# A change to a kernel

A Trainium2 kernel in raw Bass. Each change is traced through the code before it is run; then its result is given, and at the end why.

## The inputs

The reference program's inputs, by name, type and shape:

~~~text
x: float32 [8, 128, 512]
ctx_4096: float32 [8, 128, 512]
L0_attn_Wqkv: float32 [512, 384]
L0_attn_bqkv: float32 [384]
L0_attn_Wo: float32 [128, 512]
L0_attn_bo: float32 [512]
L0_ffn_W: float32 [512, 512]
L0_ffn_b: float32 [512]
L0_ffn_A: float32 [64, 512]
L0_ffn_B: float32 [512, 64]
L0_ffn_gate_w: float32 [4, 512]
L0_ffn_gate_b: float32 [4]
L1_attn_wq: float32 [512, 4096]
L1_attn_wk: float32 [512, 1024]
L1_attn_wv: float32 [512, 1024]
L1_attn_wo: float32 [4096, 512]
L1_xattn_Wq: float32 [512, 4096]
L1_xattn_bq: float32 [4096]
L1_xattn_Wkv: float32 [512, 2048]
L1_xattn_bkv: float32 [2048]
L1_xattn_Wo: float32 [4096, 512]
L1_xattn_bo: float32 [512]
L1_ffn_gate_w: float32 [8, 512]
L1_ffn_lora_A: float32 [8, 64, 512]
L1_ffn_lora_B: float32 [8, 512, 64]
~~~

## The kernel

This version passes the check below. Parts that the changes do not touch are left out, as marked.

~~~python
from contextlib import ExitStack
import concourse.bass as bass
from concourse import mybir
F32 = mybir.dt.float32
F32R = mybir.dt.float32r
U32 = mybir.dt.uint32
ALU = mybir.AluOpType
ACT = mybir.ActivationFunctionType
AX = mybir.AxisListType
P = 128
B = 8
D = 512
NC = D // P
TOK = B * P
HALF = TOK // 2
HB = B // 2
HD = 128
GROUPS = 8
REP = 4
TILES = 2 + REP
WT = TILES * D
WO = NC * D
NT, NO = WT // D, WO // D
# ... lines 24 to 28 left out
LR, NE0 = 64, 4
NE = 8
# ... lines 31 to 33 left out
C_ID, C_COS, C_SIN, C_CAUSAL, C_BLOCK, C_GROUP, C_SEG, C_IOTA, C_POW = 0, 128, 256, 384, 512, 640, 648, 712, 720
# ... lines 35 to 37 left out
def build(nc, x_in, ctx_in, w_tile, w_out, biases, consts, rows, out):
    with ExitStack() as stack:
        def sb(name, shape, dt=F32):
            return stack.enter_context(nc.sbuf_tensor(name, shape, dt))
        def sem(name):
            return stack.enter_context(nc.semaphore(name))
        x = sb("x", [P, B, D])
        xTh, xTl = sb("xTh", [P, NC, TOK], F32R), sb("xTl", [P, NC, TOK], F32R)
        cTh, cTl = sb("cTh", [P, NC, TOK], F32R), sb("cTl", [P, NC, TOK], F32R)
        raw = sb("raw", [P, RING, D])
        wth, wtl = sb("wth", [P, WT], F32R), sb("wtl", [P, WT], F32R)
# ... lines 49 to 52 left out
        VT = sb("VT", [P, 2, HALF])
        Vh, Vl = sb("Vh", [P, B, HD], F32R), sb("Vl", [P, B, HD], F32R)
        prob = sb("prob", [P, 2, D])
# ... lines 56 to 61 left out
        row = sb("row", [P, D + NE])
# ... lines 63 to 71 left out
        rden = sb("rden", [P, 2, NC, XH])
        logit, below = sb("logit", [P, HB, NE]), sb("below", [P, HB, NE])
        first, second = sb("first", [P, HB, NE]), sb("second", [P, HB, NE])
        weight = sb("weight", [P, 2, HB, NE])
        best = sb("best", [P, 6, HB])
        keep = sb("keep", [P, HB, LR])
        ps = stack.enter_context(nc.psum_tensor("ps", [P, 8, D], F32))
        pA = [ps[:, 0, :], ps[:, 1, :]]
        pS = [ps[:, 2, :], ps[:, 3, :]]
        pT = [ps[:, 4, :], ps[:, 5, :]]
        pO, pY = ps[:, 6, :], ps[:, 7, :]
        ident = cst[:, C_ID:C_ID + P]
# ... lines 84 to 122 left out
        def split_tile_hi(act, s, k, used=None):
            p = (k + NO) % RING
            act.wait_ge(raw_in[p], s * 32 + (32 if k == NT - 1 else 16))
            if used is not None:
                act.wait_ge(*used)
            act.activation(wth[:, k * D:(k + 1) * D], raw[:, p, :], ACT.Copy).then_inc(t_hi, 1)
        def split_tile_lo(pool, s, k):
            c = slice(k * D, (k + 1) * D)
            pool.wait_ge(t_hi, s * NT + k + 1)
            pool.tensor_tensor(wtl[:, c], raw[:, (k + NO) % RING, :], wth[:, c].bitcast(F32), ALU.subtract)\
                .then_inc(t_lo, 1)
        def split_out_hi(act, s, k):
# ... lines 135 to 137 left out
            act.activation(woh[:, k * D:(k + 1) * D], raw[:, k, :], ACT.Copy).then_inc(o_hi, 1)
        def split_out_lo(eng, s, k):
            c = slice(k * D, (k + 1) * D)
            eng.wait_ge(o_hi, s * NO + k + 1)
            eng.tensor_tensor(wol[:, c], raw[:, k, :], woh[:, c].bitcast(F32), ALU.subtract).then_inc(o_lo, 1)
        def mm3(pe, o, wh, wl, xh, xl, first, last, before=None):
            mm = pe.matmul(o, wl, xh, start=first, stop=False)
            if before is not None:
                mm.then_inc(before, 1)
            pe.matmul(o, wh, xl, start=False, stop=False)
            return pe.matmul(o, wh, xh, start=False, stop=last)
        def wt_tile(w, c, t):
            return w[:, t * D + c * P:t * D + (c + 1) * P]
        def tile_product(pe, o, t, half, src_h, src_l, before=None):
            cols = slice(half * HALF, (half + 1) * HALF)
            for c in range(NC):
                mm = mm3(pe, o, wt_tile(wth, c, t), wt_tile(wtl, c, t), src_h[:, c, cols], src_l[:, c, cols],
                         c == 0, c == NC - 1, before if c == 0 else None)
            return mm
        def turn_pe(pe, k, b, before=None):
            if k == 0:
                pe.wait_ge(x_loaded[b], 16)
            else:
                pe.wait_ge(normed, NORMS[k - 1] + b + 1)
            if b >= 2:
                pe.wait_ge(xt_lo, TURNS[k] + b - 1)
            for c in range(NC):
                t = pe.transpose(pA[b % 2][:, c * P:(c + 1) * P], x[:, b, c * P:(c + 1) * P], ident)
                if c == 0 and before is not None:
                    t.then_inc(before, 1)
            t.then_inc(xt_turned, 1)
        def turn_act(act, k, b):
            act.wait_ge(xt_turned, TURNS[k] + b + 1)
            act.activation(xTh[:, :, b * P:(b + 1) * P], four(pA[b % 2]), ACT.Copy).then_inc(xt_hi, 1)
        def turn_dve(dve, k, b):
            dve.wait_ge(xt_hi, TURNS[k] + b + 1)
            dve.tensor_tensor(xTl[:, :, b * P:(b + 1) * P], four(pA[b % 2]),
                              xTh[:, :, b * P:(b + 1) * P].bitcast(F32), ALU.subtract).then_inc(xt_lo, 1)
        def residual_bias(pool, k, b, loads):
            if b == 0:
                pool.wait_ge(row_in, 16 * loads)
            pool.wait_ge(xt_turned, TURNS[k] + b + 1)
            pool.tensor_tensor(x[:, b, :], x[:, b, :], row[:, 0:D], ALU.add).then_inc(res_ready, 1)
        def norm_stats(dve, k, b, summed=None):
            if summed is None:
# ... lines 183 to 186 left out
            if b % HB == HB - 1:
                h = slice(b - HB + 1, b + 1)
                dve.wait_ge(mv_ready, NORMS[k] + b + 1)
                dve.tensor_scalar(vare[:, h], mv[:, h, 1], EPS, None, ALU.add).then_inc(var_ready, 1)
        def norm_pow(pool, k, half):
            h = slice(half * HB, (half + 1) * HB)
            pool.wait_ge(var_ready, HALVES[k] + half + 1)
            pool.tensor_tensor(rstd[:, h], vare[:, h], cst[:, C_POW:C_POW + HB], ALU.pow).then_inc(rstd_ready, 1)
        def norm_apply(dve, k, half):
            dve.wait_ge(rstd_ready, HALVES[k] + half + 1)
            for b in range(half * HB, (half + 1) * HB):
                dve.tensor_scalar(x[:, b, :], x[:, b, :], mv[:, b, 0:1], rstd[:, b:b + 1], ALU.subtract, ALU.mult)\
                    .then_inc(normed, 1)
        class Softmax:
            def __init__(self, name):
# ... lines 202 to 205 left out
                self.exp = sem(name + "_exp")
                self.recip = sem(name + "_recip")
                self.prob = sem(name + "_prob")
        def soft_max(dve, sf, u, n, mask, s_free=None):
            dve.wait_ge(sf.scores, u + 1)
            src = four(pS[n])
            if mask:
                dve.tensor_tensor(four(sm[:, n, :]), src, causal, ALU.add).then_inc(sf.masked, 1)
# ... lines 214 to 218 left out
        def soft_exp(act, sf, u, n, mask):
            act.wait_ge(sf.bias, u + 1)
            for h in range(4):
                src = (sm[:, n, :] if mask else pS[n])[:, h * P:(h + 1) * P]
                a = act.activation(prob[:, n, h * P:(h + 1) * P], src, ACT.Exp, bias=nbias[:, n, h:h + 1],
                                   scale=SCALE, accum_out=esum[:, n, h:h + 1])
            a.then_inc(sf.exp, 1)
        def soft_recip(dve, sf, u, n):
            dve.wait_ge(sf.exp, u + 1)
            dve.reciprocal(rsum[:, n, :], esum[:, n, :]).then_inc(sf.recip, 1)
        def soft_norm(pool, sf, u, n):
            pool.wait_ge(sf.recip, u + 1)
            pool.tensor_tensor(four(prob[:, n, :]), four(prob[:, n, :]),
                               rsum[:, n, :].unsqueeze(2).to_broadcast([P, 4, P]), ALU.mult).then_inc(sf.prob, 1)
        l0 = Softmax("l0")
        a_ready, a_free = sem("l0_tile_ready"), sem("l0_tile_copied")
        l0_vturned, l0_vcopied = sem("l0_vturned"), sem("l0_vcopied")
        l0_pturned, l0_pcopied = sem("l0_pturned"), sem("l0_pcopied")
        l0_o, l0_ohi, l0_olo, l0_y = sem("l0_o"), sem("l0_ohi"), sem("l0_olo"), sem("l0_y")
# ... lines 238 to 250 stand in the diff
            return cst[:, c:c + n].unsqueeze(1).to_broadcast([P, HB, n])
        def halves_of(bufs, half, rows=P):
            return bufs[2 * half][0:rows, :], bufs[2 * half + 1][0:rows, :]
        down_bufs = [PTh, PTl, OTh, OTl]
        def e_gates(pe, half):
# ... lines 256 to 269 stand in the diff
                pe.wait_ge(e_hw, b - 1)
            xc = slice(b * P, (b + 1) * P)
            for c in range(NC):
                w = slice(c * D, (c + 1) * D)
                mm = mm3(pe, pS[b % 2], xTh[:, c, xc], xTl[:, c, xc], wth[:, w], wtl[:, w], c == 0, c == NC - 1,
                         o_used if b == 1 and c == 0 else None)
            mm.then_inc(e_up, 1)
        def e_exps(act, half):
            act.wait_ge(e_diff, half + 1)
            act.activation(logit[:, :, :], logit[:, :, :], ACT.Exp).then_inc(e_exp, 1)
# ... lines 280 to 286 stand in the diff
                dve.tensor_tensor(below[:, :, :], src, cast4(top, NE), ALU.is_lt).then_inc(e_step, 1)
                dve.wait_ge(e_step, n + 2)
                dve.scalar_tensor_tensor(below[:, :, :], below[:, :, :], float(NE), of_all(C_IOTA, NE),
                                         ALU.mult, ALU.add).then_inc(e_step, 1)
                dve.wait_ge(e_step, n + 3)
                dve.tensor_reduce(index, below[:, :, :], AX.X, ALU.min).then_inc(e_step, 1)
# ... lines 293 to 299 stand in the diff
            dve.wait_ge(e_exp, half + 1)
            first_best(s0 + 1, lg, first[:, :, :], best[:, 1, :], best[:, 2, :])
            dve.scalar_tensor_tensor(second[:, :, :], first[:, :, :], -4.0, lg, ALU.mult, ALU.add)\
                .then_inc(e_step, 1)
            dve.wait_ge(e_step, s0 + 7)
            first_best(s0 + 7, second[:, :, :], second[:, :, :], best[:, 3, :], best[:, 4, :])
            dve.tensor_tensor(best[:, 5, :], best[:, 1, :], best[:, 3, :], ALU.add).then_inc(e_step, 1)
            dve.tensor_tensor(first[:, :, :], first[:, :, :], second[:, :, :], ALU.add).then_inc(e_step, 1)
            dve.wait_ge(e_step, s0 + 14)
            dve.reciprocal(best[:, 5, :], best[:, 5, :]).then_inc(e_scale, 1)
            dve.tensor_tensor(lg, lg, first[:, :, :], ALU.mult).then_inc(e_scale, 1)
            dve.wait_ge(e_scale, 3 * half + 2)
            dve.tensor_tensor(weight[:, half, :, :], lg, cast4(best[:, 5, :], NE), ALU.mult).then_inc(e_scale, 1)
        class Grouped:
            def __init__(self, name, slot, k, cross):
                self.slot, self.k, self.cross = slot, k, cross
                self.soft = Softmax(name)
                self.tile_ready = sem(name + "_tile_ready")
                self.rope_m = None if cross else sem(name + "_rope_m")
                self.tile_done = sem(name + "_tile_done")
                self.vt = None if cross else sem(name + "_vt")
# ... lines 321 to 326 left out
        xattn = Grouped("gx", SLOT_XATTN, 4, True)
# ... lines 328 to 336 left out
        def tile_dst(t, half):
            c = slice(half * HALF, (half + 1) * HALF)
            return KT[:, c] if t == K_TILE else VT[:, half, :] if t == V_TILE else qT[:, t - 1, c]
        def tile_evacuated(g, i, j):
            if g.cross:
                return g.tile_done, i * TILES_OF + NT + j + 1
# ... lines 343 to 345 left out
        def pe_first_tile(pe, g, k):
            pe.wait_ge(t_lo, g.slot * NT + k + 1)
            if k == (1 if g.cross else 0):
                pe.wait_ge(xt_lo, TURNS[g.k] + HB)
            if k >= 2:
                pe.wait_ge(g.tile_done if g.cross else g.rope_m, k - 1)
            sh, sl = (cTh, cTl) if g.cross and k in (K_TILE, V_TILE) else (xTh, xTl)
            tile_product(pe, pA[k % 2], k, 0, sh, sl).then_inc(g.tile_ready, 1)
        def pe_first(pe, g, tiles):
            for k in tiles:
                pe_first_tile(pe, g, k)
        def pe_second_turns(pe, k, g=None):
            if g is not None and g.cross:
                pe.wait_ge(g.tile_done, NT)
            elif g is not None:
                pe.wait_ge(g.rope_m, NT - 1)
                pe.wait_ge(g.vt, 1)
            for b in range(HB, B):
                turn_pe(pe, k, b)
        def g_pe(pe, g, i, last, nxt):
            sf = g.soft
            def tile(j):
# ... lines 368 to 374 left out
                sh, sl = (cTh, cTl) if g.cross and t in (K_TILE, V_TILE) else (xTh, xTl)
                tile_product(pe, pA[j % 2], t, half, sh, sl).then_inc(g.tile_ready, 1)
            def tiles(n):
                for j in STEP_TILES[n]:
                    if not (last and j >= NT):
                        tile(j)
            def turn(n, src):
                for j in range(4):
                    t = pe.transpose(pT[n % 2][:, j * P:(j + 1) * P], src[:, j * P:(j + 1) * P], ident)
                t.then_inc(g.turned, 1)
            def turn_v(half):
                pe.wait_ge(*tile_evacuated(g, i, V_TILE - NT + half * NT)
                           if half or g.cross else (g.vt, i * 2 + 1))
                turn(V1_USE if half else 0, VT[:, half, :])
            def turn_p(b):
                pe.wait_ge(sf.prob, i * B + b + 1)
                turn(use(b), prob[:, b % 2, :])
            def scores(b):
                if g.cross:
                    pe.wait_ge(g.tile_done, i * TILES_OF + (NT if b >= HB else 0) + NT - 1)
                else:
                    pe.wait_ge(g.tile_done, i * NR + (NR if b >= HB else NR // 2))
                for h in range(REP):
                    mm = pe.matmul(pS[b % 2][:, h * P:(h + 1) * P], qT[:, h, b * P:(b + 1) * P],
                                   KT[:, b * P:(b + 1) * P], start=True, stop=True)
                    if b == 0 and h == 0:
                        mm.then_inc(o_used, 1)
                mm.then_inc(sf.scores, 1)
            def values(b):
                n = V1_USE if b == HB else use(b)
                pe.wait_ge(g.t_lo, i * NU + n + 1)
                mm3(pe, pO, Vh[:, b, :], Vl[:, b, :], PTh[:, :], PTl[:, :], True, True).then_inc(g.o, 1)
            def project(b):
# ... lines 408 to 411 left out
                for h in range(REP):
                    c = slice(h * P, (h + 1) * P)
                    w = slice(h * D, (h + 1) * D)
                    mm = mm3(pe, pY, OTh[:, c], OTl[:, c], woh[:, w], wol[:, w], h == 0, h == REP - 1)
                mm.then_inc(g.y, 1)
# ... lines 417 to 424 left out
            for b in range(1, B):
# ... lines 426 to 429 left out
                    turn_v(1)
                if b < B - 1:
                    tiles(b)
# ... lines 433 to 462 stand in the diff
            if g.cross:
                act.activation(tile_dst(t, half), bank, ACT.Identity, bias=bias).then_inc(g.tile_done, 1)
            else:
                act.activation(tile_dst(t, half), bank, ACT.Copy).then_inc(g.vt, 1)
        def act_first(act, g, tiles):
            for k in tiles:
                if g.cross or k == V_TILE:
                    c = g.slot * 8 + k
                    act_evacuate(act, g, k, 0, pA[k % 2], k + 1, tbias[:, c:c + 1])
        def g_act(act, g, i, last, nxt):
            sf = g.soft
            def evacuate(j):
                t = j % NT
                if (last and j >= NT) or not (g.cross or t == V_TILE):
                    return
                c = i * 8 + ((g.slot + j // NT) * 8 + t)
                act_evacuate(act, g, t, 0 if j >= NT else 1, pA[j % 2], i * TILES_OF + (NT + j + 1),
                             tbias[:, bass.ds(c, 1)])
            def split_high(n, o):
                act.wait_ge(g.turned, i * NU + n + 1)
                act.activation(o, four(pT[n % 2]), ACT.Copy).then_inc(g.t_hi, 1)
            def split_v(half):
                split_high(V1_USE if half else 0, Vh[:, half * HB:(half + 1) * HB, :])
            def exps(b):
# ... lines 487 to 490 left out
                for h in range(REP):
                    c = slice(h * P, (h + 1) * P)
                    src = pS[n][:, c] if g.cross else sm[:, n, c]
                    a = act.activation(prob[:, n, c], src, ACT.Exp, bias=nbias[:, n, h:h + 1],
                                       scale=SCALE, accum_out=esum[:, n, h:h + 1])
                a.then_inc(sf.exp, 1)
# ... lines 497 to 503 left out
            evacuate(0)
            exps(1)
            split_v(0)
            evacuate(1)
            out_chunks([2, 3])
            split_high(use(0), four(PTh[:, :]))
            evacuate(2)
            next_tile(0)
            for b in range(B):
                if b:
# ... lines 514 to 516 left out
                    if b < B - 1:
                        exps(b + 1)
                        for j in STEP_TILES[b]:
                            evacuate(j)
                        if b < NT:
# ... lines 522 to 541 stand in the diff
            n = r % 2
            dve.wait_ge(g.tile_ready, ready)
            if added_before is not None:
                dve.wait_ge(g.tile_done, added_before)
            dve.tensor_tensor(four(m1[:, n, :]), four(bank), cosT, ALU.mult)
            for a in range(2):
                s, d = slice((1 - a) * 64, (2 - a) * 64), slice(a * 64, a * 64 + 64)
                sn = cst[s, C_SIN:C_SIN + P].unsqueeze(1).to_broadcast([64, HB, P])
                op = dve.tensor_tensor(four(m2[d, n, :]), four(bank[s, :]), sn, ALU.mult)
            op.then_inc(g.rope_m, 1)
        def dve_first(dve, g, tiles):
            for k in tiles:
                if not g.cross and k != V_TILE:
                    dve_rope(dve, g, pA[k % 2], k + 1, k, k - 1 if k >= 2 else None)
        def g_dve(dve, g, i, last, nxt):
            sf = g.soft
            def rope(j):
                if not (last and j >= NT) and not g.cross and j % NT != V_TILE:
                    r = rope_index(j)
                    dve_rope(dve, g, pA[j % 2], i * TILES_OF + (NT + j + 1), r, i * NR + (r - 1))
            def split_low(n, o, hi):
                dve.wait_ge(g.t_hi, i * NU + n + 1)
                dve.tensor_tensor(o, four(pT[n % 2]), hi.bitcast(F32), ALU.subtract).then_inc(g.t_lo, 1)
            def split_v(half):
                h = slice(half * HB, (half + 1) * HB)
# ... lines 567 to 572 left out
            def add(b):
                dve.wait_ge(g.y, i * B + b + 1)
                if g.cross:
                    dve.wait_ge(res_ready, BIASES[g.k] + b + 1)
                dve.tensor_tensor(x[:, b, :], pY, x[:, b, :], ALU.add).then_inc(g.y_added, 1)
                if last:
                    dve.wait_ge(g.y_added, (GROUPS - 1) * B + b + 2)
                    norm_stats(dve, g.k, b, True)
            def maxima(b):
# ... lines 582 to 584 left out
                if not g.cross:
                    dve.tensor_tensor(four(sm[:, n, :]), src, causal, ALU.add).then_inc(sf.masked, 1)
# ... lines 587 to 591 left out
            def recip(b):
                dve.wait_ge(sf.exp, i * B + b + 1)
# ... lines 594 to 597 left out
            def turns(bs):
                for b in bs:
                    turn_dve(dve, nxt[0], b)
# ... lines 601 to 611 left out
            for b in range(1, B):
# ... lines 613 to 617 left out
                    split_v(1)
                if b < B - 1:
                    recip(b + 1)
# ... lines 621 to 637 stand in the diff
        def pool_rope(pool, g, t, half, r, value):
            pool.wait_ge(g.rope_m, value)
            pool.tensor_tensor(tile_dst(t, half), m1[:, r % 2, :], m2[:, r % 2, :], ALU.add).then_inc(g.tile_done, 1)
        def pool_first(pool, g, tiles):
            for k in tiles:
                if not g.cross and k != V_TILE:
                    pool_rope(pool, g, k, 0, k, k + 1)
        def g_pool(pool, g, i, last, nxt):
            sf = g.soft
            def rope(j):
                if not (last and j >= NT) and not g.cross and j % NT != V_TILE:
                    r = rope_index(j)
                    pool_rope(pool, g, j % NT, 0 if j >= NT else 1, r, i * NR + (r + 1))
            def norm(b):
                n = b % 2
                pool.wait_ge(sf.recip, i * B + b + 1)
                pool.tensor_tensor(four(prob[:, n, :]), four(prob[:, n, :]),
                                   rsum[:, n, :].unsqueeze(2).to_broadcast([P, 4, P]), ALU.mult).then_inc(sf.prob, 1)
# ... lines 656 to 661 left out
            for b in range(1, B):
                if b < B - 1:
                    norm(b + 1)
                for j in STEP_TILES[b]:
                    rope(j)
                if b < NT:
# ... lines 668 to 676 stand in the diff
            with eng.Fori(0, GROUPS - 1) as i:
                one(eng, g, i, False, None)
            one(eng, g, GROUPS - 1, True, nxt)
# ... lines 680 to 682 left out
        def _(sp):
# ... lines 684 to 696 left out
            sp.dma_start(row[:, D:D + NE], rows[R_GATE:R_GATE + NE].partition_broadcast(P)).then_inc(row_in, 16)
# ... lines 698 to 706 left out
        def _(pe):
            pe.wait_ge(const_in, 16)
            def ctx_turn(b):
# ... lines 710 to 712 left out
                for c in range(NC):
                    cc = slice(c * P, (c + 1) * P)
                    pe.transpose(pT[b % 2][:, cc], prob[:, b % 2, cc], ident)
                    t = pe.transpose(pS[b % 2][:, cc], ctx_raw[:, b, cc], ident)
                t.then_inc(c_turned, 1)
            def ctx_kv(b):
# ... lines 719 to 721 left out
                for c in range(NC):
                    cc = slice(c * P, (c + 1) * P)
                    mm = pe.matmul(pO[:, 0:P], sm[:, b % 2, cc], m1[:, b % 2, cc], start=(c == 0), stop=(c == NC - 1))
                mm.then_inc(c_kv, 1)
# ... lines 726 to 730 left out
            for b in range(B):
                turn_pe(pe, 0, b)
            pe.wait_ge(t_lo, NT)
            pe.wait_ge(c_kvm, B)
            def l0_vturn(half):
                pe.wait_ge(a_free, half * 3 + 2)
                for j in range(4):
                    t = pe.transpose(pT[half][:, j * P:(j + 1) * P], VT[:, half, j * P:(j + 1) * P], ident)
                t.then_inc(l0_vturned, 1)
            for j, (t, half) in enumerate(L0_TILES):
# ... lines 741 to 743 left out
                tile_product(pe, pA[j % 2], t, half, xTh, xTl).then_inc(a_ready, 1)
# ... lines 745 to 747 left out
            for half in range(2):
                for j in range(4):
                    b = half * HB + j
                    mm = pe.matmul(pS[half][:, j * P:(j + 1) * P], qT[:, 0, b * P:(b + 1) * P],
                                   KT[:, b * P:(b + 1) * P], start=True, stop=True)
                    if b == 0:
                        mm.then_inc(t_used, 1)
                mm.then_inc(l0.scores, 1)
            pe.wait_ge(o_lo, NO)
            for half in range(2):
                pe.wait_ge(l0.prob, half + 1)
                pe.wait_ge(l0_vcopied, half + 1)
                for j in range(4):
                    t = pe.transpose(pT[half][:, j * P:(j + 1) * P], prob[:, half, j * P:(j + 1) * P], ident)
                t.then_inc(l0_pturned, 1)
            for half in range(2):
# ... lines 764 to 766 left out
                for j in range(4):
                    c = slice(j * P, (j + 1) * P)
                    mm = pe.matmul(pO[:, c], m1[:, half, c], sm[:, half, c], start=True, stop=True)
                mm.then_inc(l0_o, 1)
                pe.wait_ge(l0_olo, half + 1)
                for j in range(4):
                    b = half * HB + j
                    c = slice(j * P, (j + 1) * P)
                    if b >= 2:
                        pe.wait_ge(added, ADDS[0] + b - 1)
                    mm3(pe, pA[b % 2], OTh[:, c], OTl[:, c], woh[:, 0:D], wol[:, 0:D], True, True).then_inc(l0_y, 1)
            def x2_product(b):
# ... lines 779 to 782 left out
                for c in range(NC):
                    o = ps[:, pair + c // 2, (c % 2) * (P + XH):(c % 2 + 1) * (P + XH)]
                    mm = pe.matmul(o, prob[:, b % 2, c * P:(c + 1) * P], kvm[:, b, :], start=True, stop=True)
                    if b == 0 and c == 0:
                        mm.then_inc(o_used, 1)
                mm.then_inc(x2_num, 1)
            def x2_turn(b):
# ... lines 790 to 792 left out
                for c in range(NC):
                    t = pe.transpose(ps[:, 6 + b % 2, c * P:(c + 1) * P], m2[:, b % 2, c * P:(c + 1) * P], ident)
# ... lines 795 to 799 left out
            for b in range(HB):
                turn_pe(pe, 2, b)
            x2_turn(B - 1)
            UP = [pS[0], pS[1], pO, pY]
            pe.wait_ge(t_lo, 2 * NT)
# ... lines 805 to 818 stand in the diff
                    pe.wait_ge(added, ADDS[2] + b - 3)
                xc = slice(b * P, (b + 1) * P)
                for c in range(NC):
                    w = slice(c * D, (c + 1) * D)
                    mm3(pe, UP[b % 4], xTh[:, c, xc], xTl[:, c, xc], woh[:, w], wol[:, w], c == 0, False)
            def f_turn(half):
                pe.wait_ge(f_hm, half + 1)
                for j in range(HB):
                    t = pe.transpose(pT[half][0:LR, j * P:(j + 1) * P], m1[:, half, j * LR:(j + 1) * LR], ident)
                t.then_inc(f_turned, 1)
            def f_down(b):
                pe.wait_ge(f_lo, b // HB + 1)
                c, w = slice((b % HB) * P, (b % HB + 1) * P), slice(V_TILE * D, (V_TILE + 1) * D)
                th, tl = halves_of(down_bufs, b // HB, LR)
# ... lines 833 to 847 stand in the diff
                f_down(b)
            pe_first(pe, attn, range(NT))
            pe_second_turns(pe, attn.k, attn)
            grouped(pe, g_pe, attn, (xattn.k, xattn))
            grouped(pe, g_pe, xattn, (5, None))
            def e_turn(b):
                pe.wait_ge(e_hw, b + 1)
                if b >= 2:
                    pe.wait_ge(e_lo, b - 1)
                for c in range(NC):
                    t = pe.transpose(pT[b % 2][:, c * P:(c + 1) * P], m1[:, b % 2, c * P:(c + 1) * P], ident)
                t.then_inc(e_turned, 1)
            def e_down(b):
                pe.wait_ge(e_lo, b + 1)
                if b >= 2:
                    pe.wait_ge(added, ADDS[5] + b - 1)
                th, tl = halves_of(down_bufs, b % 2)
                for c in range(NC):
# ... lines 866 to 881 stand in the diff
        @block.scalar
        def _(act):
            def ctx_exp(b):
# ... lines 885 to 887 left out
                act.activation(prob[:, b % 2, :], ctx_raw[:, b, :], ACT.Exp, bias=cmax[:, b:b + 1],
                               accum_out=csum[:, b:b + 1]).then_inc(c_exp, 1)
            ctx_exp(0)
            for b in range(B):
# ... lines 892 to 896 left out
                act.activation(sm[:, b % 2, :], pT[b % 2], ACT.Copy)
                act.activation(cTh[:, :, b * P:(b + 1) * P], four(pS[b % 2]), ACT.Copy).then_inc(c_act, 1)
# ... lines 899 to 903 left out
            for b in range(B):
                turn_act(act, 0, b)
            for j, (t, half) in enumerate(L0_TILES):
                act.wait_ge(a_ready, j + 1)
                act.activation(tile_dst(t, half), pA[j % 2], ACT.Identity, bias=tbias[:, t:t + 1]).then_inc(a_free, 1)
                if t == 1:
                    act.wait_ge(l0_vturned, half + 1)
                    act.activation(m1[:, half, :], pT[half], ACT.Copy).then_inc(l0_vcopied, 1)
# ... lines 912 to 915 left out
            for half in range(2):
                act.wait_ge(l0_pturned, half + 1)
                act.activation(sm[:, half, :], pT[half], ACT.Copy).then_inc(l0_pcopied, 1)
            for half in range(2):
# ... lines 920 to 922 left out
                act.activation(OTh[:, :], pO, ACT.Copy).then_inc(l0_ohi, 1)
            act.wait_ge(res_ready, BIASES[0] + B)
            act.dma_start(row[:, 0:D], rows[R_B1:R_B1 + D].partition_broadcast(P)).then_inc(row_in, 16)
            for b in range(B):
                act.wait_ge(normed, NORMS[0] + b + 1)
                if b >= 2:
                    act.wait_ge(x2_num, b - 1)
# ... lines 930 to 941 stand in the diff
            act.wait_ge(res_ready, BIASES[2] + B)
            act.dma_start(row[:, 0:D], rows[R_BO5:R_BO5 + D].partition_broadcast(P)).then_inc(row_in, 16)
            for b in range(HB):
                turn_act(act, attn.k, b)
            split_tile_hi(act, SLOT_ATTN, NT - 1, (f_y, B))
            act_first(act, attn, range(NT))
            for b in range(HB, B):
                turn_act(act, attn.k, b)
            grouped(act, g_act, attn, (xattn.k, xattn))
# ... lines 951 to 962 stand in the diff
        def _(dve):
            dve.wait_ge(const_in, 16)
            for b in range(B):
                op = dve.tensor_copy(kvm[:, b, P:P + XH], cst[:, C_GROUP:C_GROUP + XH])
# ... lines 967 to 990 left out
            for b in range(B):
                turn_dve(dve, 0, b)
# ... lines 993 to 996 left out
            for half in range(2):
                dve.wait_ge(l0_ohi, half + 1)
                dve.tensor_tensor(OTl[:, :], pO, OTh[:, :].bitcast(F32), ALU.subtract).then_inc(l0_olo, 1)
                for j in range(HB):
# ... lines 1001 to 1003 left out
                    dve.tensor_tensor(x[:, b, :], pA[b % 2], x[:, b, :], ALU.add).then_inc(added, 1)
                    norm_stats(dve, 0, b)
                if half:
                    norm_apply(dve, 0, 0)
            norm_apply(dve, 0, 1)
# ... lines 1009 to 1023 left out
            for b in range(B):
                if b < B - 1:
                    x2_divide(b + 1)
                if b == B - 1:
                    for c in range(HB):
                        turn_dve(dve, 2, c)
                dve.wait_ge(x2_turned, b + 1)
                dve.tensor_tensor(x[:, b, :], ps[:, 6 + b % 2, :], x[:, b, :], ALU.add).then_inc(added, 1)
                norm_stats(dve, 1, b)
                if b == 5:
                    norm_apply(dve, 1, 0)
            dve.wait_ge(row_in, 32)
            def f_choose(half):
                s0 = 6 * half
# ... lines 1038 to 1044 stand in the diff
                dve.wait_ge(f_step, s0 + 1)
                dve.tensor_reduce(top, lg, AX.X, ALU.max).then_inc(f_step, 1)
                dve.wait_ge(f_step, s0 + 2)
                dve.tensor_tensor(bl, lg, cast4(top, NE0), ALU.is_lt).then_inc(f_step, 1)
                dve.wait_ge(f_step, s0 + 3)
                dve.scalar_tensor_tensor(bl, bl, float(NE), of_all(C_IOTA, NE0), ALU.mult, ALU.add).then_inc(f_step, 1)
# ... lines 1051 to 1053 left out
                dve.tensor_tensor(keep[:, :, :], of_all(C_SEG, LR), cast4(index, LR), ALU.is_le).then_inc(f_step, 1)
                dve.wait_ge(f_step, s0 + 6)
                dve.tensor_tensor(m1[:, half, 0:HB * LR].rearrange("p (j r) -> p j r", j=HB), keep[:, :, :],
                                  four_seqs[:, :, 0:LR], ALU.mult).then_inc(f_hm, 1)
            f_choose(0)
            norm_apply(dve, 1, 1)
            for b in range(HB, B):
                turn_dve(dve, 2, b)
            for b in range(B):
                if b % HB == 0:
# ... lines 1064 to 1070 stand in the diff
                        turn_dve(dve, attn.k, c)
                dve.wait_ge(f_y, b + 1)
                dve.wait_ge(res_ready, BIASES[2] + b + 1)
                dve.tensor_tensor(x[:, b, :], [pS[0], pS[1], pO, pY][b % 4], x[:, b, :], ALU.add).then_inc(added, 1)
                norm_stats(dve, 2, b)
                if b == 5:
                    norm_apply(dve, 2, 0)
            dve_first(dve, attn, range(2))
            norm_apply(dve, 2, 1)
            dve_first(dve, attn, range(2, NT))
            for b in range(HB, B):
                turn_dve(dve, attn.k, b)
            for g in (attn, xattn):
                dve.sem_inc(g.y_added, 1)
            grouped(dve, g_dve, attn, (xattn.k, xattn))
            grouped(dve, g_dve, xattn, (5, None))
            def e_weigh(b):
                dve.wait_ge(e_up, b + 1)
                if b % HB == 0:
                    dve.wait_ge(e_scale, 3 * (b // HB) + 3)
                if b >= 2:
                    dve.wait_ge(e_turned, b - 1)
                dve.tensor_tensor(m1[:, b % 2, :].rearrange("p (e r) -> p e r", e=NE),
# ... lines 1094 to 1117 stand in the diff
        def _(pool):
            pool.wait_ge(const_in, 16)
            for k in range(NT):
# ... lines 1121 to 1123 left out
            for b in range(B):
                residual_bias(pool, 0, b, 2)
# ... lines 1126 to 1135 left out
            for b in range(B):
                residual_bias(pool, 2, b, 3)
            for k in range(NT - 1):
                split_tile_lo(pool, SLOT_ATTN, k)
            norm_pow(pool, 2, 0)
            norm_pow(pool, 2, 1)
# ... lines 1142 to 1148 stand in the diff
                split_out_lo(pool, SLOT_MOE, k)
            norm_pow(pool, 5, 0)
            norm_pow(pool, 5, 1)
def constants():
# ... lines 1153 to 1169 left out
    c[:, C_SEG:C_SEG + LR] = np.searchsorted([8, 16, 32, 64], np.arange(LR), side="right")
    c[:, C_IOTA:C_IOTA + NE] = np.arange(NE)
# ... lines 1172 to 1175 left out
def layout(a):
# ... lines 1177 to 1188 left out
    first = wt[1, 0].reshape(P, NC, P)
    first[:, :, :LR] = chunks(a["L0_ffn_A"].T)
    first[:, :, LR:LR + NE0] = chunks(a["L0_ffn_gate_w"].T)
    wt[1, V_TILE, :LR] = a["L0_ffn_B"].T
# ... lines 1193 to 1210 left out
    wt[s, :NC] = a["L1_ffn_lora_A"].reshape(D, D).T.reshape(NC, P, D)
    wt[s, NC].reshape(P, NC, P)[:, :, :NE] = chunks(a["L1_ffn_gate_w"].T)
# ... lines 1213 to 1217 left out
    rows[R_GATE:R_GATE + NE0] = a["L0_ffn_gate_b"]
# ... lines 1219 to 1231 left out
~~~

## The check

Each version is built for the chip and then run in the instruction-level simulator with its race detector on. The run must end, and the outputs must be finite and agree with the reference within bounds. A version can fail by a data race, a semaphore race, a deadlock, NaN or inf, wrong values, a read of memory that it has not written, or a refusal by the build. The simulator fills memory that was never written with NaN and refuses most reads of bytes that still belong to an earlier tile.

## Change 1, to the kernel above

~~~diff
--- before.py
+++ after.py
@@ -238,13 +238,27 @@
         L0_TILES = [(t, half) for half in range(2) for t in (K_TILE, V_TILE, 1)]
         x2_exp, x2_num, x2_rden = sem("x2_exp"), sem("x2_num"), sem("x2_rden")
         x2_mul, x2_turned = sem("x2_mul"), sem("x2_turned")
-        f_ah, f_hm = sem("f_ah"), sem("f_hm")
+        f_ah, f_acopied, f_aturned, f_hm = (sem("f_" + n) for n in ("ah", "acopied", "aturned", "hm"))
         f_step = sem("f_step")
         f_turned, f_hi, f_lo, f_y = (sem("f_" + n) for n in ("turned", "hi", "lo", "y"))
-        e_gate, e_up, e_diff, e_exp, e_hw = (sem("e_" + n) for n in ("gate", "up", "diff", "exp", "hw"))
+        e_gate, e_gcopied, e_gturned = sem("e_gate"), sem("e_gcopied"), sem("e_gturned")
+        e_up, e_diff, e_exp, e_hw = (sem("e_" + n) for n in ("up", "diff", "exp", "hw"))
+        GATE_BANK = [pT[0], pA[0]]
         e_step = sem("e_step")
         e_scale = sem("e_scale")
         e_turned, e_hi, e_lo, e_y = (sem("e_" + n) for n in ("turned", "hi", "lo", "y"))
+        def narrow_product(pe, bank, half, w0, n):
+            xc = slice(half * HALF, (half + 1) * HALF)
+            for c in range(NC):
+                w = slice(w0 + c * P, w0 + c * P + n)
+                mm = mm3(pe, bank[0:n, :], wth[:, w], wtl[:, w], xTh[:, c, xc], xTl[:, c, xc], c == 0, c == NC - 1)
+            return mm
+        def narrow_turn(pe, bank, half, n):
+            for j in range(HB):
+                t = pe.transpose(bank[:, j * P:j * P + n], prob[0:n, half, j * P:(j + 1) * P], ident[0:n, 0:n])
+            return t
+        def narrow_copy(act, bank, half, n):
+            return act.activation(prob[0:n, half, :], bank[0:n, :], ACT.Copy)
         def cast4(ap, n):
             return ap.unsqueeze(2).to_broadcast([P, HB, n])
         def of_all(c, n):
@@ -256,14 +270,13 @@
             pe.wait_ge(xt_lo, TURNS[5] + (half + 1) * HB)
             if half == 0:
                 pe.wait_ge(t_lo, SLOTS * NT)
-            for j in range(HB):
-                b = half * HB + j
-                xc = slice(b * P, (b + 1) * P)
-                o = (pA if half else pT)[0][:, j * NE:(j + 1) * NE]
-                for c in range(NC):
-                    w = slice(NC * D + c * P, NC * D + c * P + NE)
-                    mm = mm3(pe, o, xTh[:, c, xc], xTl[:, c, xc], wth[:, w], wtl[:, w], c == 0, c == NC - 1)
-            mm.then_inc(e_gate, 1)
+            narrow_product(pe, GATE_BANK[half], half, NC * D, NE).then_inc(e_gate, 1)
+        def e_gates_turn(pe, half):
+            pe.wait_ge(e_gcopied, half + 1)
+            narrow_turn(pe, GATE_BANK[half], half, NE).then_inc(e_gturned, 1)
+        def e_gates_copy(act, half):
+            act.wait_ge(e_gate, half + 1)
+            narrow_copy(act, GATE_BANK[half], half, NE).then_inc(e_gcopied, 1)
         def e_hidden(pe, b):
             pe.wait_ge(xt_lo, TURNS[5] + b + 1)
             if b >= 2:
@@ -280,7 +293,7 @@
         def e_choose(dve, half):
             s0 = 14 * half
             lg = logit[:, :, :]
-            bank = (pA if half else pT)[0][:, 0:HB * NE].rearrange("p (j e) -> p j e", j=HB)
+            bank = GATE_BANK[half].rearrange("p (j n) -> p j n", j=HB)[:, :, 0:NE]
             def first_best(n, src, one_hot, top, index):
                 dve.tensor_reduce(top, src, AX.X, ALU.max).then_inc(e_step, 1)
                 dve.wait_ge(e_step, n + 1)
@@ -293,7 +306,7 @@
                 dve.wait_ge(e_step, n + 4)
                 dve.tensor_tensor(one_hot, of_all(C_IOTA, NE), cast4(index, NE), ALU.is_equal).then_inc(e_step, 1)
                 dve.wait_ge(e_step, n + 5)
-            dve.wait_ge(e_gate, half + 1)
+            dve.wait_ge(e_gturned, half + 1)
             dve.tensor_reduce(best[:, 0, :], bank, AX.X, ALU.max, negate=True).then_inc(e_step, 1)
             dve.wait_ge(e_step, s0 + 1)
             dve.tensor_tensor(lg, bank, cast4(best[:, 0, :], NE), ALU.add).then_inc(e_diff, 1)
@@ -433,30 +446,27 @@
                     if last and b == HB and not g.cross:
                         pe_first(pe, nxt[1], [0])
                     project(b - 1)
-                    if last and b == 6:
-                        if not g.cross:
-                            pe.wait_ge(nxt[1].tile_done, 1)
-                        for c in range(HB):
-                            turn_pe(pe, nxt[0], c)
                 elif not last:
                     tile(10)
                     project(b - 1)
                 else:
-                    if g.cross:
-                        e_gates(pe, 0)
-                    else:
-                        pe_first(pe, nxt[1], [1])
+                    if not g.cross:
+                        pe.wait_ge(nxt[1].tile_done, 1)
+                    for c in range(HB // 2):
+                        turn_pe(pe, nxt[0], c)
                     project(b - 1)
+                    for c in range(HB // 2, HB):
+                        turn_pe(pe, nxt[0], c)
                 values(b)
             if not last:
                 tile(11)
             elif g.cross:
-                e_hidden(pe, 0)
+                e_gates(pe, 0)
             else:
-                pe_first(pe, nxt[1], [2])
+                pe_first(pe, nxt[1], [1])
             project(B - 1)
             if last and nxt[1] is not None:
-                pe_first(pe, nxt[1], range(3, NT))
+                pe_first(pe, nxt[1], range(2, NT))
                 pe_second_turns(pe, *nxt)
         def act_evacuate(act, g, t, half, bank, n, bias=None):
             act.wait_ge(g.tile_ready, n)
@@ -522,20 +532,19 @@
                             next_tile(b)
                         if last and b == HB and not g.cross:
                             act_first(act, nxt[1], [0])
-                        if last and b == 6:
+                    else:
+                        evacuate(10)
+                        if last:
                             for c in range(HB):
                                 turn_act(act, nxt[0], c)
-                    else:
-                        evacuate(10)
-                        if last and nxt[1] is not None:
-                            act_first(act, nxt[1], [1])
                 act.wait_ge(g.o, i * B + b + 1)
                 act.activation(OTh[:, :], pO, ACT.Copy).then_inc(g.o_hi, 1)
             evacuate(11)
             if last and g.cross:
+                e_gates_copy(act, 0)
                 e_exps(act, 0)
             if last and nxt[1] is not None:
-                act_first(act, nxt[1], range(2, NT))
+                act_first(act, nxt[1], range(1, NT))
                 for b in range(HB, B):
                     turn_act(act, nxt[0], b)
         def dve_rope(dve, g, bank, ready, r, added_before):
@@ -621,17 +630,17 @@
                     for j in STEP_TILES[b]:
                         rope(j)
                     add(b - 1)
-                    if last and b == 5:
+                    if last and b == 6:
                         norm_apply(dve, g.k, 0)
-                    if last and b == 6:
+                else:
+                    if last:
                         turns(range(HB))
-                else:
                     add(b - 1)
                     rope(10)
             out_low(B - 1)
+            add(B - 1)
             if last and g.cross:
                 e_choose(dve, 0)
-            add(B - 1)
             if last and nxt[1] is not None:
                 norm_apply(dve, g.k, 1)
                 turns(range(HB, B))
@@ -668,9 +677,6 @@
                     split_tile_lo(pool, i + (g.slot + 1), b)
                 if last and b == HB:
                     norm_pow(pool, g.k, 0)
-                if last and b == 6 and not g.cross:
-                    for c in range(HB):
-                        residual_bias(pool, nxt[0], c, 4)
             if last:
                 norm_pow(pool, g.k, 1)
         def grouped(eng, one, g, nxt):
@@ -805,14 +811,10 @@
             pe.wait_ge(o_lo, 2 * NO)
             def f_ranks(half):
                 pe.wait_ge(xt_lo, TURNS[2] + (half + 1) * HB)
-                for j in range(HB):
-                    b = half * HB + j
-                    for c in range(NC):
-                        xc = slice(b * P, (b + 1) * P)
-                        w = slice(c * P, c * P + LR + NE0)
-                        mm = mm3(pe, pT[half][:, j * P:j * P + LR + NE0], xTh[:, c, xc], xTl[:, c, xc],
-                                 wth[:, w], wtl[:, w], c == 0, c == NC - 1)
-                mm.then_inc(f_ah, 1)
+                narrow_product(pe, pT[half], half, 0, LR + NE0).then_inc(f_ah, 1)
+            def f_ranks_turn(half):
+                pe.wait_ge(f_acopied, half + 1)
+                narrow_turn(pe, pT[half], half, LR + NE0).then_inc(f_aturned, 1)
             def f_up(b):
                 pe.wait_ge(xt_lo, TURNS[2] + b + 1)
                 if b >= 4:
@@ -833,15 +835,19 @@
                 mm3(pe, UP[b % 4], th[:, c], tl[:, c], wth[0:LR, w], wtl[0:LR, w], False, True).then_inc(f_y, 1)
             f_ranks(0)
             f_up(0)
+            f_ranks_turn(0)
             f_up(1)
             for b in range(HB, B):
                 turn_pe(pe, 2, b)
-            f_ranks(1)
             for b in range(B):
                 if b % HB == 0:
                     f_turn(b // HB)
                 if b < B - 2:
                     f_up(b + 2)
+                if b == 0:
+                    f_ranks(1)
+                if b == 1:
+                    f_ranks_turn(1)
                 if b == B - 1:
                     for c in range(HB):
                         turn_pe(pe, attn.k, c)
@@ -866,16 +872,22 @@
                     cc, w = slice(c * P, (c + 1) * P), slice(c * D, (c + 1) * D)
                     mm = mm3(pe, ps[:, 6 + b % 2, :], th[:, cc], tl[:, cc], woh[:, w], wol[:, w], c == 0, c == NC - 1)
                 mm.then_inc(e_y, 1)
+            e_hidden(pe, 0)
+            e_gates_turn(pe, 0)
             e_hidden(pe, 1)
+            for b in range(HB, B):
+                turn_pe(pe, 5, b)
             e_turn(0)
-            pe_second_turns(pe, 5)
-            for b in range(B):
-                if b:
-                    e_turn(b)
-                if b < B - 2:
-                    e_hidden(pe, b + 2)
+            e_hidden(pe, 2)
+            for b in range(B):
+                if b < B - 1:
+                    e_turn(b + 1)
+                if b < B - 3:
+                    e_hidden(pe, b + 3)
+                if b == 0:
+                    e_gates(pe, 1)
                 if b == 1:
-                    e_gates(pe, 1)
+                    e_gates_turn(pe, 1)
                 if b == 0:
                     pe.wait_ge(o_lo, SLOTS * NO)
                 e_down(b)
@@ -930,12 +942,19 @@
                 act.activation(prob[:, b % 2, :], x[:, b, :], ACT.Exp).then_inc(x2_exp, 1)
                 if 1 <= b < 1 + NO:
                     split_out_hi(act, 1, b - 1)
-            for b in range(B):
+            def f_ranks_copy(half):
+                act.wait_ge(f_ah, half + 1)
+                narrow_copy(act, pT[half], half, LR + NE0).then_inc(f_acopied, 1)
+            for b in range(HB):
+                turn_act(act, 2, b)
+            f_ranks_copy(0)
+            for b in range(HB, B):
                 turn_act(act, 2, b)
             def f_split(half):
                 act.wait_ge(f_turned, half + 1)
                 act.activation(halves_of(down_bufs, half, LR)[0], pT[half][0:LR, :], ACT.Copy).then_inc(f_hi, 1)
             f_split(0)
+            f_ranks_copy(1)
             for k in range(NT - 1):
                 split_tile_hi(act, SLOT_ATTN, k, (f_ah, 2))
             f_split(1)
@@ -951,12 +970,13 @@
             grouped(act, g_act, xattn, (5, None))
             for k in range(NO):
                 split_out_hi(act, SLOT_MOE, k)
-            for b in range(B):
-                if b == 1:
-                    for c in range(HB, B):
-                        turn_act(act, 5, c)
+            for b in range(HB, B):
+                turn_act(act, 5, b)
+            for b in range(B):
                 act.wait_ge(e_turned, b + 1)
                 act.activation(halves_of(down_bufs, b % 2)[0], pT[b % 2], ACT.Copy).then_inc(e_hi, 1)
+                if b == 1:
+                    e_gates_copy(act, 1)
                 if b == 2:
                     e_exps(act, 1)
         @block.vector
@@ -1038,7 +1058,7 @@
                 four_seqs = pT[half].rearrange("p (j n) -> p j n", j=HB)
                 lg, bl = logit[:, :, 0:NE0], below[:, :, 0:NE0]
                 top, index = best[:, 0, :], best[:, 1, :]
-                dve.wait_ge(f_ah, half + 1)
+                dve.wait_ge(f_aturned, half + 1)
                 dve.tensor_tensor(lg, four_seqs[:, :, LR:LR + NE0],
                                   row[:, D:D + NE0].unsqueeze(1).to_broadcast([P, HB, NE0]), ALU.add)\
                     .then_inc(f_step, 1)
@@ -1064,7 +1084,7 @@
                     dve.wait_ge(f_hi, b // HB + 1)
                     th, tl = halves_of(down_bufs, b // HB, LR)
                     dve.tensor_tensor(tl, pT[b // HB][0:LR, :], th.bitcast(F32), ALU.subtract).then_inc(f_lo, 1)
-                if b == 0:
+                if b == 1:
                     f_choose(1)
                 if b == B - 1:
                     for c in range(HB):
@@ -1094,24 +1114,27 @@
                                   pS[b % 2].rearrange("p (e r) -> p e r", e=NE),
                                   weight[:, b // HB, b % HB, :].unsqueeze(2).to_broadcast([P, NE, D // NE]),
                                   ALU.mult).then_inc(e_hw, 1)
-            e_weigh(0)
-            norm_apply(dve, xattn.k, 1)
-            e_weigh(1)
-            for b in range(B):
+            def e_split(b):
                 dve.wait_ge(e_hi, b + 1)
                 th, tl = halves_of(down_bufs, b % 2)
                 dve.tensor_tensor(tl, pT[b % 2], th.bitcast(F32), ALU.subtract).then_inc(e_lo, 1)
-                if b == 0:
-                    for c in range(HB, B):
-                        turn_dve(dve, 5, c)
-                if b == 2:
-                    e_choose(dve, 1)
+            norm_apply(dve, xattn.k, 1)
+            e_weigh(0)
+            for b in range(HB, B):
+                turn_dve(dve, 5, b)
+            e_weigh(1)
+            e_split(0)
+            for b in range(B):
                 if b < B - 2:
                     e_weigh(b + 2)
+                if b < B - 1:
+                    e_split(b + 1)
                 dve.wait_ge(e_y, b + 1)
                 dve.tensor_tensor(x[:, b, :], ps[:, 6 + b % 2, :], x[:, b, :], ALU.add).then_inc(added, 1)
                 norm_stats(dve, 5, b)
-                if b == 5:
+                if b == 1:
+                    e_choose(dve, 1)
+                if b == B - 2:
                     norm_apply(dve, 5, 0)
             norm_apply(dve, 5, 1)
         @block.gpsimd
@@ -1142,7 +1165,7 @@
             split_tile_lo(pool, SLOT_ATTN, NT - 1)
             pool_first(pool, attn, range(NT))
             grouped(pool, g_pool, attn, (xattn.k, xattn))
-            for b in range(HB, B):
+            for b in range(B):
                 residual_bias(pool, xattn.k, b, 4)
             grouped(pool, g_pool, xattn, (5, None))
             for k in range(NO):
~~~

### Trace

1. Hunks in order:
- Header: new semaphores `f_acopied`, `f_aturned`, `e_gcopied`, `e_gturned`; `GATE_BANK = [pT[0], pA[0]]`; helpers `narrow_product`, `narrow_turn`, `narrow_copy`, staging through `prob`.
- `e_gates` and `e_choose`: the gate product is made with weights stationary, copied to `prob`, then transposed into the same bank.
- `g_pe`: first-half turns go to b=7 around `project(6)`; cross gates come after `values(7)`; attn next tile 1 takes the place of tile 2.
- `g_act`, `g_dve`, `g_pool`: turns at b=7, `norm_apply` at 6, `e_choose(0)` after `add(7)`, all eight residual biases after the attn group.
- f section: `f_ranks`, copy, turn; half 1 moves into the loop.
- MoE tail: PE, ACT and DVE loops reordered; `e_choose(1)` at b=1, `norm_apply(5,0)` at 6.

2. Shapes. `narrow_product` calls `mm3(pe, bank[0:n, :], wth[:, w], ...)`: stationary [128, n], moving [128, 512], output [n, 512] fp32, which is exactly one 2 KiB bank. n is 8 or 68. The Trainium skill limits a matmul output to one bank, and `first_mm` clears 96 partitions for M=68. That is harmless, since the bank holds one group over c=0..3. `narrow_turn` takes [n, 128] with `ident[0:n, 0:n]` to [128, n] at column `j*P`. Readers use `"p (j n) -> p j n"` and take `0:NE`, or `0:LR` and `LR:LR+NE0`, so the columns match. All transposed bytes were written by `narrow_copy` over the whole 512 columns.

3. Is the bank overwritten while ACT still reads it? PE waits `e_gcopied, half + 1` (or `f_acopied`), incremented by that copy. The same wait orders the `prob` read. DVE waits `e_gturned`/`f_aturned`, incremented by the last transpose; matmuls complete in program order. Closed for both sections.

4. `prob` as staging. In f, act writes `prob[0:68, half]` after `f_ah`, which PE raises after every `x2_product`, so those reads are done. Later attn exps wait on scores, which PE issues after `f_ranks_turn(1)`. In the MoE, `e_gate` 1 follows `turn_p(6)` and `turn_p(7)` on PE, so both `prob` halves are free of readers.

5. f section by hand. PE: `f_ranks(0)`, `f_up(0)`, then wait `f_acopied` 1. ACT has `turn_act(2, 0..3)` first, for which PE already turned 0..3; no cycle. `f_choose(0)` then runs, `norm_apply(1,1)` follows, PE turns 4..7, and ACT and DVE serve them. Loop b=0: `f_turn(0)` waits `f_hm` 1, hence DVE has finished pT[0]; `f_ranks(1)` waits xt_lo TURNS[2]+8, supplied by DVE before its loop; `f_down(0)` waits `f_lo` 1 from act's `f_split(0)`. ACT then copies half 1. PE b=1 turns it before `f_down(1)`. DVE b=1 meets `f_choose(1)` before `f_y` 2: it needs only `f_aturned` 2. PE b=2 `f_up(4)` needs `added` +1, given at DVE b=0; b=3 needs +2, given at DVE b=1. b=4 `f_turn(1)` needs `f_hm` 2.

6. Can attn weights overwrite `wth` while half 1 is still to read it? `split_tile_hi(act, SLOT_ATTN, k, (f_ah, 2))` waits for the second product, and `f_split(1)` stands after it on ACT. `wtl` writes follow `t_hi`. The V tile waits `(f_y, B)`.

7. Group tail, b=7, attn. PE waits `nxt[1].tile_done` 1 so pA[0] is evacuated, then turns 0 and 1. These need `normed`, from `norm_apply` at DVE b=6 after `add(5)`; the pool power was issued at b=4. `project(6)` follows, then turns 2 and 3, which wait xt_lo +1 and +2. DVE does `turns(range(HB))` before `add(6)`. Could DVE sit in turns while `project(6)` needs it? What it must supply for `project(6)` is the low split of group 6 and `add(5)`. `add(5)` is in trip 6. The low split has to precede `add(6)`, and only `turns` now stands printed between; the split itself is in left-out lines 613 to 617, before the changed lines. So DVE turns 0, 1 finish, PE passes `project(6)`, and turns 2, 3 finish. ACT does its four turns before `OTh` of b=7, and `values(7)` comes after PE's turns: consistent.

8. After the loop, tile 1 waits xt_lo TURNS[4]+4, which also frees pA[1]. ACT has `OTh(7)` before `act_first(range(1, NT))`, so `project(7)` is not starved; tile 2 waits tile_done 1, tile 3 waits 2. Removed removals: the [1] and [2] calls reappear as `[1]` and `range(2, NT)`, so every tile is issued once.

9. Pool biases: removed from trip 6, now b=0..7 after the group. b=0 keeps `row_in` 64. Each waits its own turn, so x is already transposed. Last-half turns need xattn `t_lo`, issued by pool for b<6 within the group, before the biases. Cross `add` still waits `res_ready`. No cycle.

10. xattn tail. `e_gates(0)` writes pT[0] after `values(7)`, which waits the last `t_lo`, so all DVE reads of pT have finished. DVE does `add(7)`, then `e_choose(0)`. PE does `project(7)`, `e_hidden(0)`, `e_gates_turn(0)`: forward only. `o_used` stays on `e_hidden(1)`, before the turns that ACT reaches after `split_out_hi`.

11. MoE loop. Before it: DVE `norm_apply`, `e_weigh(0)` (e_up 1, e_scale 3), turns 4..7, `e_weigh(1)`, `e_split(0)`. PE: hidden 1, turns, `e_turn(0)`, `e_hidden(2)` on e_hw 1. `e_turn(0)` overwrites pT[0]; e_hw 1 follows e_scale 3, so `e_choose(0)` is done there.
Trip 0: PE `e_turn(1)`, `e_hidden(3)` (e_hw 2), `e_gates(1)` into pA[0] after xt_lo +8, `e_down(0)`. DVE `e_weigh(2)` (e_up 3), `e_split(1)`, e_y 1.
Trip 1: ACT copies gates after e_hi 2. PE `e_turn(2)` (e_hw 3, e_lo 1), `e_hidden(4)`, `e_gates_turn(1)`, `e_down(1)`. DVE `e_split(2)` needs e_hi 3, issued before ACT's `e_exps(1)`; then `e_choose(1)` gives e_diff 2 and gets e_exp 2.
Trip 2: `e_weigh(4)` waits e_scale 6, now available.
Last: hidden 7 at b=4, turn 7 at b=6, so each of eight occurs once.

12. Does the earlier `e_turn(b+1)` let ACT overwrite `PTh` while `e_down` reads it? `e_turn(2)` is after `e_down(0)` on PE, so `e_turned` 3 means `e_down(0)` has finished; the low half follows `e_hi` 3. m1 is guarded by `e_turned, b - 1` in `e_weigh`. `norm_apply(5,0)` at 6 only comes later.

13. Weighing: no fault appears in the printed lines. The riskiest new access is the transpose back into the bank that ACT has just read, closed by `pe.wait_ge(e_gcopied, half + 1)` and its f counterpart. The remaining doubt is the left-out waits in the group loops. The forecast is that the version will pass.

Verdict before the run: it passes the check (chance of passing: 86 in 100).

### Result

The version passed the check.

## Why change 1 passed

A near version deadlocked:

~~~text
DeadlockException: Deadlock detected!
simulate(): machine quiescent with 26 timeline(s) still parked — deadlock:
  core 0 I-181: parked on SemWait { wait: SyncWait { sync_type: semaphore, id: 144, ant_name: Some("normed"), wait_mode: sem_ge_imm, wait_value: Some(41), wait_reg: None }, receive_overhead_ns: 0 }
  core 0 I-2913: parked on SemWait { wait: SyncWait { sync_type: semaphore, id: 191, ant_name: Some("e_lo"), wait_mode: sem_ge_imm, wait_value: Some(3), wait_reg: None }, receive_overhead_ns: 12 }
[cut]
~~~

From that version to this one:

~~~diff
--- before.py
+++ after.py
@@ -978,4 +978,5 @@
                 if b == 1:
                     e_gates_copy(act, 1)
+                if b == 2:
                     e_exps(act, 1)
         @block.vector
~~~

The change moves `e_choose(dve, 1)` to `if b == 1`, behind `e_weigh(b + 2)` and `e_split(b + 1)`. On DVE, trip 1 therefore runs `e_split(2)` first, which waits `dve.wait_ge(e_hi, b + 1)`, that is `e_hi` 3. ACT raises the third `e_hi` in its own trip 2. Only after `e_split(2)` and the wait for `e_y` 2 does DVE reach `e_choose(1)` and raise `e_diff` to 2.

ACT's `e_exps(act, 1)` waits `e_diff` 2. Under `if b == 2` it follows the third `e_hi` increment, so every wait points backwards.

The near version lacks that `if` line, so `e_exps(act, 1)` runs in trip 1, straight after `e_gates_copy(act, 1)`. ACT then holds for `e_diff` 2 before giving `e_hi` 3, while DVE holds for `e_hi` 3 before giving `e_diff` 2.

The message fits. The parked wait `e_lo` 3 is likely PE in `e_down(2)`, since `e_lo` 3 comes from `e_split(2)`. `normed` 41 is likely a later consumer of the last norm. The ACT and DVE waits are not in the visible part.

The deciding rule comes from the code: two in-order queues must not each wait for an increment that the other issues later. The earlier kernel also kept `e_exps(act, 1)` at `b == 2`, with `e_choose(1)` behind the third `e_hi` on DVE.

On a chip. No chip run of this version is shown, and a pass in the simulator leaves that open.

The trace in hindsight. One link in step 5 is misstated: act's `f_split(0)` raises `f_hi`, and `f_lo` 1 comes from DVE's subtract after it; the order holds all the same. Step 11 decided it: it puts `e_hi` 3 before `e_exps(1)` on ACT and `e_split(2)` before `e_choose(1)` on DVE, which is the order the near version broke. Step 13 named another access as the riskiest, the transpose into the bank just copied.

Step 7 rested on left-out lines for the low split of group 6. Step 10 rested on `use`, which is not printed, for the last `t_lo`. The pass settles, for the simulator, the doubt in step 13 about left-out waits in the group loops.

To carry over. When software-pipelined loops on two engines are shifted against each other, list each engine's trip in issue order and check that a handshake such as `e_diff`/`e_exp` is not placed before the increment (`e_hi` 3) that the other engine needs to reach it.
